# A change to a kernel

A Trainium2 kernel in raw Bass. Each change is traced through the code before it is run; then its result is given, and at the end why.

## The inputs

The reference program's inputs, by name, type and shape:

~~~text
x: float32 [1250, 1024]
src: int32 [20000]
dst: int32 [20000]
edge_weight: float32 [20000]
L0_gnn_wenc: float32 [500, 1024]
L0_gnn_benc: float32 [500]
L0_gnn_wdec: float32 [1024, 500]
L0_gnn_bdec: float32 [1024]
L0_gnn_conv_weight: float32 [500, 500]
L0_gnn_lin_weight: float32 [500, 500]
L0_ffn_rhs: float32 [1024, 1024]
L1_gnn_W1: float32 [1024, 512]
L1_gnn_b1: float32 [512]
L1_gnn_Wg: float32 [4, 1024, 1]
L1_gnn_bg: float32 [4, 1]
L1_ffn_W_r: float32 [1024, 1024]
L1_ffn_W_k: float32 [1024, 1024]
L1_ffn_W_v: float32 [1024, 1024]
L1_ffn_mu_r: float32 [1024]
L1_ffn_mu_k: float32 [1024]
~~~

## The kernel

This version passes the check below. Parts that the changes do not touch are left out, as marked.

~~~python
from contextlib import ExitStack
import concourse.bass as bass
# ... lines 3 to 9 stand in the diff
N, D, E = 1250, 1024, 20000
TN = 125
NT = N // TN
CH = E // TN
EMB = 500
MB = EMB // TN
KD = D // 128
H = 512
STEPS = 4
W = 25
NWIN = N // W
PADN = N + W
HALF = 512
MAGIC = float(3 << 22)
# ... lines 24 to 36 stand in the diff
          Wr_t, Wk_t, Wv_t, mu_r, mu_k, out):
    with ExitStack() as ctx:
        def sem(name):
            return ctx.enter_context(nc.semaphore(name))
# ... lines 41 to 46 stand in the diff
            return at(off, a * b, rows).rearrange("p (a b) -> p a b", b=b)
        edges = tiles(0, 2 * NT, PADN)
        counts = edges[:, NT:2 * NT, :]
        X = tiles(0, NT, D)
# ... lines 51 to 70 stand in the diff
        o_e = o_d + NT * H
        xin = [at(o_e + b * D, D) for b in range(2)]
        y = [at(o_e + (2 + b) * D, D) for b in range(2)]
        convw = tiles(o_e, MB, EMB)
        linw = tiles(o_e + 2 * D, MB, EMB)
        raw1 = [at(o_e + b * D, D, 128) for b in range(2)]
        qtile = at(o_e, D // 2).bitcast(BF16)
        b1_row = at(o_e, H)
        tmp = [at(o_e + D + b * H, H) for b in range(2)]
        o_f = o_e + 4 * D
        bdec_row = at(o_f, D)
        rs_row = at(o_f + D, D, 128)
# ... lines 83 to 89 stand in the diff
        e_f = columns(2, 2).rearrange("p (a c) -> p a c", a=2)
        e_w = columns(4)
        w_part = columns(5, 3).rearrange("p (a c) -> p a c", a=3)
        src_lo, s0, s1, s2, key0, key = (columns(8 + i) for i in range(6))
        base_i = columns(14).bitcast(I32)
        extremes = at(o_d, 2 * CH).rearrange("p (a c) -> p a c", a=2)
        reduced = at(o_d + 2 * CH, 2 * CH).rearrange("p (a c) -> p a c", a=2)
        as_bf16 = at(o_d + 4 * CH, CH // 2).bitcast(BF16)
        lo_hot = at(o_e + 2 * D, SLOTS * 252).bitcast(BF16).rearrange("p (b a s) -> p b a s", b=SLOTS, a=4)
        win_hot = at(o_e + 2 * D + SLOTS * 252, SLOTS * 125).bitcast(BF16).rearrange("p (b w) -> p b w", b=SLOTS)
        wk_off = [o_tail, o_tail + D] + [o_d + 2154 + i * D for i in range(3)] + \
                 [o_e + 2 * D, o_e + 3 * D, o_f + 2 * D]
        wk = [at(o, D, 128) for o in wk_off]
        o_l = o_tail + 2 * D
        wr = tiles(o_l, KD, D, 128)
        wv = tiles(o_l + KD * D, KD, D, 128)
        o_m = o_l + 2 * KD * D
        xl = tiles(o_m, KD, PN + 1, 128)
        xkT = tiles(o_m + 2008, KD, PN, 128)
        xrT = tiles(o_m + 4008, KD, PN, 128)
        kact = tiles(o_m + 6008, KD, PN, 128)
        gate = [at(o_m + 8008 + b * D, D) for b in range(2)]
        yl = [at(o_m + 10056 + b * D, D) for b in range(2)]
        mixt = [at(o_m + 12104 + b * PN, PN, 128) for b in range(2)]
        last_col = at(o_m + 12604, KD, 128)
        prod = tmp
        assert o_m + 12612 <= wk_off[2] and wk_off[4] + D <= o_e + D and o_f + 3 * D <= ARENA
        ident = sb("ident", [128, 128])
        identb = sb("identb", [128, 128], BF16)
        ones = sb("ones", [128, 128])
        iota = sb("iota", [128, NT * W], BF16)
        win_start = sb("win_start", [128, NWIN])
        st = sb("st", [128, 12])
        mv = sb("mv", [128, 2])
        std = sb("std", [128, 1])
        rstd = sb("rstd", [128, 1])
        eps = sb("eps", [128, 1])
        flag = sb("flag", [128, 4])
        npass_i = sb("npass_i", [128, 1], I32)
        benc_c = sb("benc_c", [128, MB])
        deg_c = sb("deg_c", [128, NT])
        dis_c = sb("dis_c", [128, NT])
        amax = sb("amax", [128, 1])
        lscale = sb("lscale", [128, NT])
        linv = sb("linv", [128, 1])
# ... lines 135 to 141 stand in the diff
        def bank(i, n=HALF, rows=TN, o=0):
            return ps[0:rows, i, o:o + n]
        def tile_of(a, t):
            return a[:, bass.ds(t, 1), :].rearrange("p a d -> p (a d)")
        ld_edges, ld_enc, ld_conv, ld_lin, ld_dec = (sem("ld_edges"), sem("ld_enc"), sem("ld_conv"),
                                                       sem("ld_lin"), sem("ld_dec"))
        ld_x = [sem("ld_x0"), sem("ld_x1")]
        ld_X = [sem(f"ld_X{i}") for i in range(len(X_PARTS))]
        ld_raw1 = [sem("ld_raw1_0"), sem("ld_raw1_1")]
        ld_raw2 = [sem("ld_raw2_0"), sem("ld_raw2_1")]
        ld_w1, ld_b1, ld_small, ld_bdec = sem("ld_w1"), sem("ld_b1"), sem("ld_small"), sem("ld_bdec")
        ld_wg = [sem("ld_wg0"), sem("ld_wg1")]
        ld_wk, ld_wr, ld_wv = sem("ld_wk"), sem("ld_wr"), sem("ld_wv")
        consts = sem("consts")
        matrices_zero, plain_ready, part01_ready, part2_ready, deg_rows = (
            sem("matrices_zero"), sem("plain_ready"), sem("part01_ready"), sem("part2_ready"), sem("deg_rows"))
        ln_var, ln_std, ln_step, ln_out = sem("ln_var"), sem("ln_std"), sem("ln_step"), sem("ln_out")
        turned, turned_out = sem("turned"), sem("turned_out")
        prep, prep_max, npass_set, window_set = sem("prep"), sem("prep_max"), sem("npass_set"), sem("window_set")
# ... lines 161 to 167 stand in the diff
                                                    sem("rround"), sem("rq"))
        q_step, q_turned, q_copied = sem("q_step"), sem("q_turned"), sem("q_copied")
# ... lines 170 to 177 stand in the diff
        k_mm, k_relu, k_sq = sem("k_mm"), sem("k_relu"), sem("k_sq")
        r_mm, r_out, v_mm, v_prod, y_out = sem("r_mm"), sem("r_out"), sem("v_mm"), sem("v_prod"), sem("y_out")
        stored = sem("stored")
        x_t = x.rearrange("(t p) d -> p t d", p=TN)
# ... lines 182 to 188 stand in the diff
            sp.dma_start(e_int[:, 0, :], src).then_inc(ld_edges, 16)
            sp.dma_start(e_int[:, 1, :], dst).then_inc(ld_edges, 16)
            sp.dma_start(e_w, edge_w).then_inc(ld_edges, 16)
            for t in range(NT):
# ... lines 193 to 197 left out
            sp.dma_start(bg_row[0:TN, :], bg.partition_broadcast(TN)).then_inc(ld_small, 16)
            sp.dma_start(mu[:, 0, :], mu_k).then_inc(ld_small, 16)
            sp.dma_start(mu[:, 1, :], mu_r).then_inc(ld_small, 16)
# ... lines 201 to 208 left out
            with sp.Fori(0, KD - 1, 2) as k:
                for b in range(2):
                    sp.wait_ge(rmax, k)
                    sp.dma_start(raw1[b], tile_of(rhs_t, k + b)).then_inc(ld_raw1[b], 16)
            sp.wait_ge(mm, NG)
            for i, (t0, k) in enumerate(X_PARTS):
                sp.dma_start(X[:, t0:t0 + k, :], x_t[:, t0:t0 + k, :]).then_inc(ld_X[i], 16)
            with sp.Fori(0, KD - 1, 2) as k:
                for b in range(2):
                    sp.wait_ge(rq, k)
                    sp.dma_start(raw2[b], tile_of(rhs_t, k + b)).then_inc(ld_raw2[b], 16)
            sp.wait_ge(dec_mm, 2 * NT)
            sp.dma_start(w1, W1.rearrange("(k p) m -> p k m", p=128)).then_inc(ld_w1, 16)
            sp.wait_ge(q_turned, NT)
            sp.dma_start(b1_row, b1.partition_broadcast(TN)).then_inc(ld_b1, 16)
            sp.wait_ge(xb_ready, NT)
            sp.dma_start(wg_row[0], Wg[0].partition_broadcast(TN)).then_inc(ld_wg[0], 16)
# ... lines 226 to 238 stand in the diff
                sp.wait_ge(y_out, 2 * t + 2)
                sp.dma_start(tile_of(out_t, t), tile_of(X, t)).then_inc(stored, 16)
            sp.wait_ge(stored, 16 * NT)
        @block.gpsimd
        def _(pool):
            pool.memset(eps[:], EPS).then_inc(consts, 1)
            pool.memset(ones[:], 1.0).then_inc(consts, 1)
            pool.memset(ident[:], 0.0).then_inc(consts, 1)
            pool.memset(identb[:], 0.0).then_inc(consts, 1)
            pool.wait_ge(consts, 4)
            for m in (ident, identb):
# ... lines 250 to 256 left out
            pool.partition_all_reduce(reduced, extremes, TN, bass.bass_isa.ReduceOp.max).then_inc(prep_max, 1)
# ... lines 258 to 261 left out
            with pool.Fori(0, npass) as j:
                with pool.Fori(0, CH - SLOTS + 1, SLOTS) as c:
                    for b in range(SLOTS):
                        pool.wait_ge(plain_ready, j * CH + c + b + 1)
                        pool.tensor_tensor(lo_hot[:, b, 2, 0:TN], lo_hot[:, b, 3, 0:TN],
                                           w_part[:, 2, bass.ds(c + b, 1)].to_broadcast([TN, TN]),
                                           ALU.mult).then_inc(part2_ready, 1)
            pool.wait_ge(edges_done, 1)
            pool.tensor_tensor(deg_sum_rows, counts[:, 0, 0:N], counts[:, 1, 0:N], ALU.add).then_inc(deg_rows, 1)
            for s in range(2, NT):
# ... lines 272 to 278 stand in the diff
            for t in range(NT):
                for i, (t0, _) in enumerate(X_PARTS):
                    if t == t0:
                        pool.wait_ge(ld_X[i], 16)
                pool.tensor_tensor(X[:, t, :], X[:, t, :], bdec_row, ALU.add).then_inc(xb_ready, 1)
                if t < KD:
                    pool.wait_ge(ld_raw2[t % 2], 16 * (t // 2 + 1))
                    pool.tensor_tensor(raw2[t % 2], raw2[t % 2], inv_row, ALU.mult).then_inc(rmul, 1)
            with pool.Fori(0, NT) as t:
# ... lines 288 to 293 stand in the diff
                pool.tensor_tensor(xt, xt, tile_of(gA, t), ALU.add).then_inc(x3_ready, 1)
            with pool.Fori(0, PAIRS) as c:
                for d in range(KD):
                    pool.wait_ge(k_relu, c * KD + d + 1)
                    pool.tensor_tensor(kact[:, d, :], kact[:, d, :], kact[:, d, :], ALU.mult).then_inc(k_sq, 1)
        @block.vector
        def _(dve):
            def stats(xt, n):
                dve.bn_stats(st[0:TN, 0:6], xt[:, 0:HALF]).then_inc(ln_step, 1)
                dve.bn_stats(st[0:TN, 6:12], xt[:, HALF:D]).then_inc(ln_step, 1)
# ... lines 304 to 308 left out
            def normalise(dst_ap, xt):
                dve.tensor_scalar(dst_ap, xt, mv[0:TN, 0:1], rstd[0:TN, :],
                                  ALU.subtract, ALU.mult).then_inc(ln_out, 1)
# ... lines 312 to 320 left out
            then(dve.tensor_scalar(extremes[:, 1, :], e_f[:, 1, :], -1.0, None, ALU.mult))
            then(dve.tensor_scalar(s0, e_f[:, 0, :], 1.0 / TN, 0.5 / TN - 0.5, ALU.mult, ALU.add))
            then(dve.tensor_scalar(s1, s0, MAGIC, None, ALU.add))
# ... lines 324 to 360 left out
            def add_chunk(start, b, i):
# ... lines 362 to 364 left out
                dve.tensor_tensor(window, bank(4 + b, 2 * NT * W).rearrange("p (a w) -> p a w", w=W),
                                  window, ALU.add).then_inc(chunk_added, 1)
            dve.wait_ge(turned, 2 * NT)
            dve.wait_ge(matrices_zero, 2)
            with dve.Fori(0, npass) as j:
                in_pass = [0]
                def step(ins):
                    in_pass[0] += 1
                    ins.then_inc(window_set, 1)
                    dve.wait_ge(window_set, j * 10 + in_pass[0])
# ... lines 375 to 384 left out
                step(dve.tensor_tensor(s0, s0, s2, ALU.mult))
                step(dve.tensor_scalar(key, s0, -1.0, None, ALU.add))
# ... lines 387 to 390 left out
                with dve.Fori(SLOTS, CH - SLOTS + 1, SLOTS) as c:
# ... lines 392 to 405 left out
                    dve.wait_ge(rmax, k)
                    dve.tensor_tensor(rs_row, raw1[k % 2], rs_row, ALU.max).then_inc(rmax, 1)
            dve.wait_ge(deg_sum, 1)
            dve.tensor_scalar(deg_c[0:TN, :], bank(4, NT), 1.0, None, ALU.max).then_inc(deg_col, 1)
# ... lines 410 to 424 stand in the diff
            dve.reciprocal(inv_row, rs_row).then_inc(rscale, 1)
            def round_rhs(k):
                dve.wait_ge(rmul, k + 1)
                dve.tensor_scalar(raw2[k % 2], raw2[k % 2], MAGIC, None, ALU.add).then_inc(rround, 1)
                dve.wait_ge(rround, k + 1)
                dve.tensor_scalar(qR[:, k, :], raw2[k % 2], -MAGIC, None, ALU.add).then_inc(rq, 1)
            for t in range(NT):
                xt = X[:, t, :]
                dve.wait_ge(xb_ready, t + 1)
                for h in range(2):
                    dve.wait_ge(dec_mm, 2 * t + h + 1)
                    xh = xt[:, h * HALF:(h + 1) * HALF]
                    dve.tensor_tensor(xh, bank(2 * (t % 2) + h), xh, ALU.add).then_inc(dec_out, 1)
                dve.wait_ge(dec_out, 2 * t + 2)
                stats(xt, t + NT)
                dve.wait_ge(q_step, 6 * t)
                normalise(y[0], xt)
# ... lines 442 to 445 left out
                dve.tensor_scalar(qscale[0:TN, :], amax[0:TN, :], 1e-12, 1.0 / 127.0, ALU.max, ALU.mult).then_inc(q_step, 1)
# ... lines 447 to 450 left out
                dve.tensor_scalar(y[0], y[0], linv[0:TN, :], MAGIC, ALU.mult, ALU.add).then_inc(q_step, 1)
                dve.wait_ge(q_step, 6 * t + 5)
                dve.wait_ge(q_turned, t)
                dve.tensor_scalar(qtile, y[0], -MAGIC, None, ALU.add).then_inc(q_step, 1)
                if t < KD:
                    round_rhs(t)
            def dot_products(gt, k, t):
                for i, (dot, junk) in enumerate(((dot_a, tmp[0]), (dot_b, tmp[1]))):
                    dve.tensor_tensor_reduce(junk, gt, wg_row[k % 2][:, i * H:(i + 1) * H], 1.0, 0.0,
                                             ALU.mult, ALU.add, dot[0:TN, t:t + 1]).then_inc(dots, 1)
            def integer_tile(t):
                if t > 2:
                    dve.wait_ge(dots, 2 * t - 4)
                for h in range(2):
# ... lines 465 to 467 left out
                    dve.scalar_tensor_tensor(tmp[h], bank(h), lscale[0:TN, t:t + 1],
                                             rs_row[0:TN, h * HALF:(h + 1) * HALF], ALU.mult,
                                             ALU.mult).then_inc(int_scaled, 1)
                    dve.wait_ge(int_scaled, 2 * t + h + 1)
                    xh = X[:, t, h * HALF:(h + 1) * HALF]
                    dve.tensor_tensor(xh, xh, tmp[h], ALU.add).then_inc(x2_ready, 1)
                dve.wait_ge(x2_ready, 2 * t + 2)
                stats(X[:, t, :], t + 2 * NT)
                dve.wait_ge(turned, 2 * NT + 2 * t)
                normalise(y[1], X[:, t, :])
            def graph_input(t):
                dve.wait_ge(g0_mm, t + 1)
                dve.tensor_tensor(gA[:, t, :], bank(4), b1_row, ALU.add).then_inc(g0_out, 1)
                dve.wait_ge(g0_out, t + 1)
                dve.wait_ge(x2_ready, 2 * min(t + 3, NT))
                dve.wait_ge(dots, 2 * t)
                dot_products(gA[:, t, :], 0, t)
            dve.wait_ge(ld_wg[0], 16)
            dve.wait_ge(ld_b1, 16)
            dve.wait_ge(q_step, 6 * NT)
            integer_tile(0)
            integer_tile(1)
            for t in range(2, NT):
                integer_tile(t)
# ... lines 492 to 536 stand in the diff
            def pair_norm(c):
                for b in range(2):
                    xt = X[:, 2 * c + b, :]
                    stats(xt, 2 * c + b + 3 * NT)
                    dve.wait_ge(pair_turned, 4 * c)
                    normalise(yl[b], xt)
            def pair_mix(c):
                for i, (mixed, ready) in enumerate(((xkT, mix_k), (xrT, mix_r))):
# ... lines 545 to 548 left out
                    for k in range(KD):
                        dve.wait_ge(part_mix, 2 * KD * c + i * KD + k + 1)
                        dve.scalar_tensor_tensor(mixed[:, k, :], xl[:, k, 1:PN + 1], mu[:, i, k:k + 1],
                                                 mixt[k % 2], ALU.mult, ALU.add).then_inc(ready, 1)
            def pair_out(c):
                for b in range(2):
                    for h in range(2):
# ... lines 556 to 559 left out
                        dve.tensor_tensor(prod[h], bank(6 + h), gate[b][:, h * HALF:(h + 1) * HALF],
                                          ALU.mult).then_inc(v_prod, 1)
                        dve.wait_ge(v_prod, n + 1)
                        xh = X[:, 2 * c + b, h * HALF:(h + 1) * HALF]
                        dve.tensor_tensor(xh, xh, prod[h], ALU.add).then_inc(y_out, 1)
# ... lines 565 to 572 left out
        def _(act):
            def root(n):
                act.wait_ge(ln_var, n + 1)
                act.activation(std[0:TN, :], mv[0:TN, 1:2], ACT.Sqrt, bias=eps[0:TN, :]).then_inc(ln_std, 1)
            act.wait_ge(consts, 8)
            for t in range(NT):
                root(t)
                for half in range(2):
                    act.wait_ge(turned, 2 * t + half + 1)
                    act.activation(xlnT[:, 4 * half:4 * half + 4, t * TN:(t + 1) * TN],
                                   bank(2 * (t % 2) + half, 4 * TN, 128).rearrange("p (k n) -> p k n", k=4),
                                   ACT.Copy).then_inc(turned_out, 1)
            def weigh(c, b, i):
                act.wait_ge(plain_ready, i + 1)
                for p in range(2):
                    last = act.activation(lo_hot[:, b, p, 0:TN], lo_hot[:, b, 3, 0:TN], ACT.Copy,
                                          scale=w_part[:, p, bass.ds(c, 1)])
                last.then_inc(part01_ready, 1)
            def group_out(n):
                act.wait_ge(mm, n + 1)
                if n < 12:
                    c0, cn = COLS[n // MB]
                    m = n % MB
                    act.activation(hT[:, m, c0:c0 + cn], bank(n % 4, cn), ACT.Sigmoid,
                                   bias=benc_c[0:TN, m:m + 1]).then_inc(mm_out, 1)
# ... lines 598 to 616 left out
            for m in range(MB):
# ... lines 618 to 620 left out
                for i, (c0, cn) in enumerate(COLS):
# ... lines 622 to 626 left out
                    act.activation(houtT[:, m, c0:c0 + cn], bank(n % 4, cn), ACT.Copy).then_inc(mm_out, 1)
                    n += 1
            def q_copy(t):
                act.wait_ge(q_turned, t + 1)
                turned_q = ps[:, 4, :].bitcast(BF16)[:, 0:KD * 126].rearrange("p (k n) -> p k n", k=KD)
                act.activation(qT[:, bass.ds(t, 1), :, :].rearrange("p t k n -> p (t k) n"),
                               turned_q[:, :, 0:TN], ACT.Copy).then_inc(q_copied, 1)
            root(NT)
            with act.Fori(0, NT - 1) as t:
# ... lines 636 to 638 left out
            def x_copy(t):
                for half in range(2):
                    act.wait_ge(g0_mm, t)
                    act.wait_ge(turned, 2 * NT + 2 * t + half + 1)
                    act.activation(xT[:, 4 * half:4 * half + 4, :],
                                   bank(2 + half, 4 * TN, 128).rearrange("p (k n) -> p k n", k=4),
                                   ACT.Copy).then_inc(turned_out, 1)
            act.wait_ge(rq, KD)
            root(2 * NT)
            with act.Fori(0, NT - 1) as t:
# ... lines 649 to 666 stand in the diff
                        act.wait_ge(pair_turned, 4 * c + 2 * b + half + 1)
                        act.activation(xl[:, 4 * half:4 * half + 4, 1 + b * TN:1 + (b + 1) * TN],
                                       bank(2 * b + half, 4 * TN, 128).rearrange("p (k n) -> p k n", k=4),
                                       ACT.Copy).then_inc(pair_copied, 1)
                act.wait_ge(last_kept, c + 1)
                act.activation(xl[:, :, 0], last_col, ACT.Copy).then_inc(col_set, 1)
            def mix_terms(c):
                act.wait_ge(pair_copied, 4 * c + 4)
                act.wait_ge(col_set, c + 1)
                for i, ready in enumerate((mix_k, mix_r)):
                    for k in range(KD):
# ... lines 678 to 683 left out
                        act.activation(mixt[k % 2], xl[:, k, 0:PN], ACT.Copy,
                                       scale=mu[:, 2 + i, k:k + 1]).then_inc(part_mix, 1)
                act.wait_ge(mix_r, KD * c + KD)
                act.activation(last_col, xl[:, :, PN], ACT.Copy).then_inc(last_kept, 1)
            def pair_out(c):
                act.wait_ge(v_mm, 4 * c)
                for d in range(KD):
                    act.wait_ge(k_mm, KD * c + d + 1)
                    act.activation(kact[:, d, :], bank(d % 4, PN, 128), ACT.Relu).then_inc(k_relu, 1)
# ... lines 693 to 711 left out
        def _(pe):
# ... lines 713 to 726 left out
            def chunk_product(b, i):
# ... lines 728 to 733 left out
                pe.matmul(bank(4 + b, NT * W, TN, NT * W), lo_hot[:, b, 3, 0:TN], win_hot[:, b, :],
                          start=False, stop=True, skip_group_check=True).then_inc(chunk_sum, 1)
            def dense_product(i):
                if i < 12 * KD:
# ... lines 738 to 745 left out
                    last = pe.matmul(bank(n % 4, cn), wenc[:, k, m * TN:(m + 1) * TN],
                                     xlnT[:, k, c0:c0 + cn], start=(k == 0), stop=(k == KD - 1))
                    if k == KD - 1:
                        last.then_inc(mm, 1)
                else:
# ... lines 751 to 757 left out
                    last = pe.matmul(bank(n % 4, EMB), hT[:, k, t * TN:(t + 1) * TN], convw[:, k, :],
                                     start=(k == 0), stop=(k == MB - 1))
                    if k == MB - 1:
                        last.then_inc(mm, 1)
# ... lines 762 to 769 left out
            with pe.If(npass > 1):
                with pe.Fori(1, npass) as j:
                    with pe.Fori(0, CH - SLOTS + 1, SLOTS) as c:
# ... lines 773 to 775 left out
            def degrees():
                pe.wait_ge(deg_rows, NT - 1)
                for t in range(NT):
# ... lines 779 to 790 stand in the diff
            for m in range(MB):
                for i, (c0, cn) in enumerate(COLS):
                    pe.wait_ge(mm_out, n - 3)
                    for s in range(NT):
                        pe.matmul(bank(n % 4, cn), h2[:, s, m * TN:(m + 1) * TN],
# ... lines 796 to 798 left out
                    for k in range(MB):
                        last = pe.matmul(bank(n % 4, cn), linw[:, k, m * TN:(m + 1) * TN], hT[:, k, c0:c0 + cn],
                                         start=False, stop=(k == MB - 1))
                    last.then_inc(mm, 1)
# ... lines 803 to 810 stand in the diff
                    pe.wait_ge(q_copied, t)
                for f in range(KD):
                    last = pe.transpose(ps[:, 4, :].bitcast(BF16)[:, f * 126:f * 126 + TN],
                                        qtile[:, f * 128:(f + 1) * 128], identb[0:TN, 0:TN])
                last.then_inc(q_turned, 1)
            pe.wait_ge(ld_dec, 16)
            pe.wait_ge(mm_out, NG)
            for t in range(NT):
                for h in range(2):
                    if t >= 2:
                        pe.wait_ge(dec_out, 2 * (t - 2) + h + 1)
                    for k in range(MB):
                        last = pe.matmul(bank(2 * (t % 2) + h), houtT[:, k, t * TN:(t + 1) * TN],
                                         wdec[:, k, h * HALF:(h + 1) * HALF], start=(k == 0), stop=(k == MB - 1))
                    last.then_inc(dec_mm, 1)
# ... lines 826 to 828 left out
            def integer_product(t):
                pe.wait_ge(q_copied, t + 1)
                pe.wait_ge(int_scaled, 2 * t)
                for h in range(2):
                    for k in range(KD):
                        lhs = qT[:, bass.ds(t, 1), k, :].rearrange("p t n -> p (t n)")
                        last = pe.matmul(bank(h), lhs, qR[:, k, h * HALF:(h + 1) * HALF],
                                         start=(k == 0), stop=(k == KD - 1))
                    last.then_inc(int_mm, 1)
            def graph_input(t):
                pe.wait_ge(turned_out, 2 * NT + 2 * t + 2)
                pe.wait_ge(g0_out, t)
                for k in range(KD):
                    last = pe.matmul(bank(4), xT[:, k, :], w1[:, k, :], start=(k == 0), stop=(k == KD - 1))
                last.then_inc(g0_mm, 1)
# ... lines 844 to 853 left out
            with pe.Fori(2, NT) as t:
                integer_product(t)
                graph_input(t - 2)
                turn_x(t - 1)
# ... lines 858 to 886 stand in the diff
                    turn(yl[b], (2 * b, 2 * b + 1), pair_turned)
            def pair_products(c, more):
                pe.wait_ge(pair_copied, 4 * c + 4)
                for d in range(KD):
                    if d >= 4:
                        pe.wait_ge(k_relu, KD * c + d - 3)
                    for k in range(KD):
                        if d == 0:
                            pe.wait_ge(mix_k, KD * c + k + 1)
                        last = pe.matmul(bank(d % 4, PN, 128), wk[k][:, d * 128:(d + 1) * 128], xkT[:, k, :],
                                         start=(k == 0), stop=(k == KD - 1))
                    last.then_inc(k_mm, 1)
                for b in range(2):
                    for h in range(2):
                        pe.wait_ge(r_out, 4 * c + max(2 * b + h - 1, 0))
                        for k in range(KD):
                            if b == 0 and h == 0:
                                pe.wait_ge(mix_r, KD * c + k + 1)
                            last = pe.matmul(bank(4 + h), xrT[:, k, b * TN:(b + 1) * TN],
                                             wr[:, k, h * HALF:(h + 1) * HALF], start=(k == 0), stop=(k == KD - 1))
                        last.then_inc(r_mm, 1)
# ... lines 908 to 910 left out
                for b in range(2):
                    for h in range(2):
                        pe.wait_ge(v_prod, 4 * c + max(2 * b + h - 1, 0))
                        for d in range(KD):
                            if b == 0 and h == 0:
                                pe.wait_ge(k_sq, KD * c + d + 1)
                            last = pe.matmul(bank(6 + h), kact[:, d, b * TN:(b + 1) * TN],
                                             wv[:, d, h * HALF:(h + 1) * HALF], start=(d == 0), stop=(d == KD - 1))
                        last.then_inc(v_mm, 1)
            pe.wait_ge(g_out, STEPS * NT)
            turn_pair(0)
            pe.wait_ge(ld_wk, 16 * KD)
# ... lines 923 to 955 left out
~~~

## The check

Each version is built for the chip and then run in the instruction-level simulator with its race detector on. The run must end, and the outputs must be finite and agree with the reference within bounds. A version can fail by a data race, a semaphore race, a deadlock, NaN or inf, wrong values, a read of memory that it has not written, or a refusal by the build. The simulator fills memory that was never written with NaN and refuses most reads of bytes that still belong to an earlier tile.

## Change 1, to the kernel above

~~~diff
--- before.py
+++ after.py
@@ -3,7 +3,9 @@
 from concourse import mybir
 F32 = mybir.dt.float32
 BF16 = mybir.dt.bfloat16
+F32R = mybir.dt.float32r
 I32 = mybir.dt.int32
+I16 = mybir.dt.int16
 ALU = mybir.AluOpType
 ACT = mybir.ActivationFunctionType
 AX = mybir.AxisListType
@@ -24,13 +26,15 @@
 EPS = 1e-5
 COLS = [(0, 418), (418, 416), (834, 416)]
 PACK = 2048
+RING = 5
+PARTS = 3 * NT
 SLOTS = 4
 DENSE = 3 * MB * KD + NT * MB
 X_PARTS = [(0, 1), (1, 2), (3, 7)]
 GROUPS = [(0, 4), (4, 4), (8, 2)]
 PAIRS = NT // 2
 PN = 2 * TN
-ARENA = 52350
+ARENA = 52360
 def group_end(n):
     return KD * min(n + 1, 12) + MB * max(n + 1 - 12, 0)
 def build(nc, x, src, dst, edge_w, wenc_t, benc, wdec_t, bdec, conv, lin_t, rhs, W1, b1, Wg, bg,
@@ -41,6 +45,11 @@
         def sb(name, shape, dt=F32):
             return ctx.enter_context(nc.sbuf_tensor(name, shape, dt))
         arena = sb("arena", [128, ARENA])
+        arena_base = nc.sbuf_base - 4 * ARENA
+        def own(name, off, shape, dt=F32R):
+            return nc.alloc_sbuf_tensor_at(name, shape, dt, offset=arena_base + 4 * off)
+        def aligned(off):
+            return -(-off // 8) * 8
         def at(off, n, rows=TN):
             return arena[0:rows, off:off + n]
         def tiles(off, a, b, rows=TN):
@@ -51,20 +60,27 @@
         o_tail = NT * D
         raw2 = [at(o_tail + b * D, D, 128) for b in range(2)]
         xT = tiles(o_tail, KD, TN, 128)
-        o_a = 2 * NT * PADN
+        o_a = aligned(2 * NT * PADN)
         xlnT = tiles(o_a, KD, N, 128)
         h2 = tiles(o_a, NT, EMB)
         qT = at(o_a, NT * KD * TN // 2, 128).bitcast(BF16).rearrange("p (t k n) -> p t k n", t=NT, k=KD)
-        gB = tiles(o_a, NT, H)
-        o_b = o_a + NT * H
+        counts16 = at(NT * PADN, NT * N // 2).bitcast(I16).rearrange("p (s n) -> p s n", n=N)
+        g_lo = own("g_lo", NT * PADN + NT * N // 2, [128, NT, H])
+        g_hi = own("g_hi", o_a, [128, NT, H])
+        o_b = aligned(o_a + NT * H)
         houtT = tiles(o_b, MB, N)
         gA = tiles(o_b, NT, H)
-        o_c = o_b + NT * H
+        state = own("state", o_b, [128, NT, H], F32)
+        o_c = aligned(o_b + NT * H)
         wenc = tiles(o_c, KD, EMB, 128)
         wdec = tiles(o_c, MB, D)
         w1 = tiles(o_c, KD, H, 128)
-        mring = tiles(o_c, NT, 4 * TN)
-        diag = tiles(o_c + NT * 4 * TN, NT, TN)
+        m_scratch = own("m_scratch", o_c, [128, RING, 4 * TN], F32)
+        o_hi = aligned(o_c + RING * 4 * TN)
+        o_lo = aligned(o_hi + RING * 4 * TN)
+        m_hi = own("m_hi", o_hi, [128, RING, 4 * TN])
+        m_lo = own("m_lo", o_lo, [128, RING, 4 * TN])
+        diag = tiles(o_lo + RING * 4 * TN, NT, TN)
         o_d = o_c + KD * H
         hT = tiles(o_d, MB, N)
         qR = at(o_d, KD * D // 2, 128).bitcast(BF16).rearrange("p (k n) -> p k n", k=KD)
@@ -83,7 +99,7 @@
         inv_row = at(o_f + 2 * D, D, 128)
         wg_row = [at(o_f + b * D, D) for b in range(2)]
         deg_sum_rows = at(o_f + 2 * D, N)
-        dis_diags = tiles(o_f + 2 * D, NT, TN)
+        first_counts = at(o_f + 2 * D, N // 2).bitcast(I16)
         def columns(i, k=1):
             return at(o_f + i * CH, k * CH)
         e_int = columns(0, 2).bitcast(I32).rearrange("p (a c) -> p a c", a=2)
@@ -135,7 +151,7 @@
         qscale = sb("qscale", [128, 1])
         dot_a = sb("dot_a", [128, NT])
         dot_b = sb("dot_b", [128, NT])
-        bias_b = sb("bias_b", [128, NT])
+        bias_b = sb("bias_b", [128, STEPS * NT])
         bg_row = sb("bg_row", [128, STEPS])
         mu = sb("mu", [128, 4, KD])
         ps = ctx.enter_context(nc.psum_tensor("ps", [128, 8, HALF], F32))
@@ -161,7 +177,7 @@
         hot_ready, chunk_sum, chunk_added, edges_done = (sem("hot_ready"), sem("chunk_sum"), sem("chunk_added"),
                                                          sem("edges_done"))
         deg_sum, deg_col, deg_root, dis_set = sem("deg_sum"), sem("deg_col"), sem("deg_root"), sem("dis_set")
-        dis_diag, dis_row, norm_set = sem("dis_diag"), sem("dis_row"), sem("norm_set")
+        counts_set = sem("counts_set")
         mm, mm_out = sem("mm"), sem("mm_out")
         dec_mm, dec_out, xb_ready = sem("dec_mm"), sem("dec_out"), sem("xb_ready")
         rabs, rmax, rmax_all, rscale, rmul, rround, rq = (sem("rabs"), sem("rmax"), sem("rmax_all"), sem("rscale"), sem("rmul"),
@@ -170,8 +186,9 @@
         int_mm, int_scaled, x2_ready = sem("int_mm"), sem("int_scaled"), sem("x2_ready")
         g0_mm, g0_out, g0_added, dots = sem("g0_mm"), sem("g0_out"), sem("g0_added"), sem("dots")
         bias_set, diag_set, a_row, tanh_out = sem("bias_set"), sem("diag_set"), sem("a_row"), sem("tanh_out")
-        m_set, slot_free, g_mm, g_out, x3_ready = (sem("m_set"), sem("slot_free"), sem("g_mm"), sem("g_out"),
-                                                   sem("x3_ready"))
+        m_set, hi_set, lo_set, g_hi_set, g_lo_set = (sem("m_set"), sem("hi_set"), sem("lo_set"), sem("g_hi_set"),
+                                                     sem("g_lo_set"))
+        slot_free, g_mm, g_out, x3_ready = sem("slot_free"), sem("g_mm"), sem("g_out"), sem("x3_ready")
         mu_set, part_mix, mix_k, mix_r = sem("mu_set"), sem("part_mix"), sem("mix_k"), sem("mix_r")
         last_kept, pair_turned, pair_copied, col_set = (sem("last_kept"), sem("pair_turned"), sem("pair_copied"),
                                                         sem("col_set"))
@@ -182,7 +199,8 @@
         out_t = out.rearrange("(t p) d -> p t d", p=TN)
         rhs_t = rhs.rearrange("(k p) n -> p k n", p=128)
         NG = 12 + NT + 12
-        NM = STEPS * len(GROUPS) * NT
+        NM = STEPS * PARTS
+        part_list = [(g, t0, cnt, s) for g, (t0, cnt) in enumerate(GROUPS) for s in range(NT)]
         block = ctx.enter_context(nc.Block())
         @block.sync
         def _(sp):
@@ -226,13 +244,15 @@
             sp.wait_ge(int_scaled, 2 * NT)
             sp.dma_start(wg_row[1], Wg[1].partition_broadcast(TN)).then_inc(ld_wg[1], 16)
             sp.wait_ge(g0_out, NT)
-            for k in range(KD):
+            for k in (0, 1, 5, 6, 7):
                 sp.dma_start(wk[k], Wk_t[k * 128:(k + 1) * 128, :]).then_inc(ld_wk, 16)
             for k in range(2, STEPS):
                 sp.wait_ge(dots, 2 * NT * (k - 1))
                 sp.dma_start(wg_row[k % 2], Wg[k].partition_broadcast(TN)).then_inc(ld_wg[k % 2], 16)
             sp.wait_ge(slot_free, NM)
             sp.wait_ge(g_out, STEPS * NT)
+            for k in (2, 3, 4):
+                sp.dma_start(wk[k], Wk_t[k * 128:(k + 1) * 128, :]).then_inc(ld_wk, 16)
             sp.dma_start(wr, Wr_t.rearrange("(k p) m -> p k m", p=128)).then_inc(ld_wr, 16)
             sp.dma_start(wv, Wv_t.rearrange("(k p) m -> p k m", p=128)).then_inc(ld_wv, 16)
             with sp.Fori(0, NT) as t:
@@ -272,7 +292,7 @@
                 pool.wait_ge(deg_rows, s - 1)
                 pool.tensor_tensor(deg_sum_rows, deg_sum_rows, counts[:, s, 0:N], ALU.add).then_inc(deg_rows, 1)
             pool.wait_ge(rmax, KD)
-            pool.wait_ge(dis_row, 1)
+            pool.wait_ge(counts_set, 2)
             pool.partition_all_reduce(inv_row, rs_row, 128, bass.bass_isa.ReduceOp.absmax).then_inc(rmax_all, 1)
             pool.wait_ge(ld_bdec, 16)
             pool.wait_ge(rscale, 2)
@@ -288,6 +308,12 @@
                 pool.wait_ge(g0_out, t + 1)
                 xt = X[:, bass.ds(t, 1), 0:H].rearrange("p a d -> p (a d)")
                 pool.tensor_tensor(xt, xt, tile_of(gA, t), ALU.add).then_inc(g0_added, 1)
+            with pool.Fori(0, STEPS) as k:
+                for p, (g, t0, cnt, s) in enumerate(part_list):
+                    m = slice(0, cnt * TN)
+                    pool.wait_ge(hi_set, k * PARTS + p + 1)
+                    pool.tensor_tensor(m_lo[0:TN, p % RING, m], m_scratch[0:TN, p % RING, m],
+                                       m_hi[0:TN, p % RING, m].bitcast(F32), ALU.subtract).then_inc(lo_set, 1)
             with pool.Fori(0, NT) as t:
                 pool.wait_ge(g_out, (STEPS - 1) * NT + t + 1)
                 xt = X[:, bass.ds(t, 1), H:D].rearrange("p a d -> p (a d)")
@@ -410,15 +436,12 @@
             dve.wait_ge(deg_root, 1)
             dve.reciprocal(dis_c[0:TN, :], deg_c[0:TN, :]).then_inc(dis_set, 1)
             dve.wait_ge(dis_set, 1)
-            for t in range(NT):
-                dve.tensor_scalar(dis_diags[:, t, :], ident[0:TN, 0:TN], dis_c[0:TN, t:t + 1], None,
-                                  ALU.mult).then_inc(dis_diag, 1)
-            dve.wait_ge(dis_row, 1)
-            for g, (t0, k) in enumerate(GROUPS):
-                with dve.Fori(0, NT) as s:
-                    part = counts[:, bass.ds(s, 1), t0 * TN:(t0 + k) * TN].rearrange("p a n -> p (a n)")
-                    dve.scalar_tensor_tensor(part, part, dis_c[0:TN, bass.ds(s, 1)], bank(5 + g, k * TN),
-                                             ALU.mult, ALU.mult).then_inc(norm_set, 1)
+            dve.tensor_copy(first_counts, counts[:, 0, 0:N]).then_inc(counts_set, 1)
+            dve.wait_ge(counts_set, 1)
+            dve.tensor_copy(counts16[:, 0, :], first_counts).then_inc(counts_set, 1)
+            for t in range(1, NT):
+                dve.wait_ge(counts_set, t + 1)
+                dve.tensor_copy(counts16[:, t, :], counts[:, t, 0:N]).then_inc(counts_set, 1)
             dve.wait_ge(rmax_all, 1)
             dve.tensor_scalar(rs_row, inv_row, 1e-12, 1.0 / 127.0, ALU.max, ALU.mult).then_inc(rscale, 1)
             dve.wait_ge(rscale, 1)
@@ -492,45 +515,60 @@
                 graph_input(t - 2)
             graph_input(NT - 2)
             graph_input(NT - 1)
-            dve.wait_ge(ld_small, 48)
-            for k in range(STEPS):
-                g_in, g_next = (gA, gB) if k % 2 == 0 else (gB, gA)
-                def matrix_parts(g):
-                    t0, cnt = GROUPS[g]
-                    with dve.Fori(0, NT) as s:
-                        dve.wait_ge(tanh_out, s + (k * len(GROUPS) + g) * NT + 1)
-                        m = mring[:, bass.ds(s, 1), 0:cnt * TN].rearrange("p a n -> p (a n)")
-                        c = counts[:, bass.ds(s, 1), t0 * TN:(t0 + cnt) * TN].rearrange("p a n -> p (a n)")
-                        dve.tensor_tensor(m, m, c, ALU.mult).then_inc(m_set, 1)
-                def new_state(g):
-                    t0, cnt = GROUPS[g]
-                    for t in range(t0, t0 + cnt):
-                        if t < t0 + cnt - 1:
-                            dve.wait_ge(g_mm, k * (NT - len(GROUPS)) + t - g + 1)
-                        else:
-                            dve.wait_ge(slot_free, (k * len(GROUPS) + g + 1) * NT)
-                        dve.tensor_tensor(g_next[:, t, :], bank(t % 5), g_in[:, t, :], ALU.add).then_inc(g_out, 1)
-                    if k + 1 < STEPS:
-                        for t in range(t0, t0 + cnt):
-                            dve.wait_ge(g_out, k * NT + t + 1)
-                            dve.wait_ge(dots, 2 * ((k + 1) * NT + t))
-                            dot_products(g_next[:, t, :], k + 1, t)
-                dve.wait_ge(dots, 2 * NT * (k + 1))
-                dve.tensor_scalar(bias_b[0:TN, :], dot_b[0:TN, :], bg_row[0:TN, k:k + 1], None,
+            def bias_and_diag(k, t0, cnt):
+                dve.wait_ge(dots, 2 * (NT * k + t0 + cnt))
+                dve.tensor_scalar(bias_b[0:TN, k * NT + t0:k * NT + t0 + cnt], dot_b[0:TN, t0:t0 + cnt], bg_row[0:TN, k:k + 1], None,
                                   ALU.add).then_inc(bias_set, 1)
-                with dve.Fori(0, NT) as t:
-                    dve.tensor_scalar(tile_of(diag, t), ident[0:TN, 0:TN], dot_a[0:TN, bass.ds(t, 1)], None,
+                for t in range(t0, t0 + cnt):
+                    dve.tensor_scalar(diag[:, t, :], ident[0:TN, 0:TN], dot_a[0:TN, t:t + 1], None,
                                       ALU.mult).then_inc(diag_set, 1)
-                matrix_parts(0)
-                matrix_parts(1)
+            def matrix_part(k, p):
+                g, t0, cnt, s = part_list[p]
+                dve.wait_ge(tanh_out, k * PARTS + p + 1)
+                m = m_scratch[0:TN, p % RING, 0:cnt * TN]
+                dve.tensor_tensor(m, m, counts16[:, s, t0 * TN:(t0 + cnt) * TN], ALU.mult).then_inc(m_set, 1)
+            def low_state(k, t):
+                dve.wait_ge(g_hi_set, k * NT + t + 1)
+                dve.scalar_tensor_tensor(g_lo[0:TN, t, :], state[0:TN, t, :], dis_c[0:TN, t:t + 1],
+                                         g_hi[0:TN, t, :].bitcast(F32), ALU.mult, ALU.subtract).then_inc(g_lo_set, 1)
+            def new_state(k, g):
+                t0, cnt = GROUPS[g]
+                if k == 0 and g == 0:
+                    dve.wait_ge(g0_added, NT)
+                for t in range(t0, t0 + cnt):
+                    if t < t0 + cnt - 1:
+                        dve.wait_ge(g_mm, k * (NT - len(GROUPS)) + t - g + 1)
+                    else:
+                        dve.wait_ge(slot_free, k * PARTS + (g + 1) * NT)
+                    dve.scalar_tensor_tensor(gA[:, t, :], bank(t % 5), dis_c[0:TN, t:t + 1], gA[:, t, :],
+                                             ALU.mult, ALU.add).then_inc(g_out, 1)
+            def next_inputs(k, g):
+                t0, cnt = GROUPS[g]
                 if k + 1 < STEPS:
                     dve.wait_ge(ld_wg[(k + 1) % 2], 16 * ((k + 1) // 2 + 1))
-                if k == 1:
-                    dve.wait_ge(g0_added, NT)
-                new_state(0)
-                matrix_parts(2)
-                new_state(1)
-                new_state(2)
+                    for t in range(t0, t0 + cnt):
+                        dve.wait_ge(g_out, k * NT + t + 1)
+                        dve.wait_ge(dots, 2 * ((k + 1) * NT + t))
+                        dot_products(gA[:, t, :], k + 1, t)
+                    bias_and_diag(k + 1, t0, cnt)
+            dve.wait_ge(ld_small, 48)
+            for t0, cnt in GROUPS:
+                bias_and_diag(0, t0, cnt)
+            for k in range(STEPS):
+                for p in range(PARTS):
+                    if p < NT:
+                        low_state(k, p)
+                    matrix_part(k, p)
+                    if p == RING - 1 and k:
+                        new_state(k - 1, 2)
+                        next_inputs(k - 1, 2)
+                    if p == NT + RING - 1:
+                        new_state(k, 0)
+                        next_inputs(k, 0)
+                    if p == 2 * NT + RING - 1:
+                        new_state(k, 1)
+                next_inputs(k, 1)
+            new_state(STEPS - 1, 2)
             dve.wait_ge(x3_ready, NT)
             dve.tensor_scalar(mu[:, 2:4, :], mu[:, 0:2, :], -1.0, 1.0, ALU.mult, ALU.add).then_inc(mu_set, 1)
             dve.memset(last_col, 0.0).then_inc(last_kept, 1)
@@ -649,18 +687,35 @@
                 root(t + 2 * NT + 1)
                 x_copy(t)
             x_copy(NT - 1)
-            with act.Fori(0, STEPS) as k:
-                act.wait_ge(bias_set, k + 1)
-                act.wait_ge(a_row, k + 1)
-                for g, (t0, cnt) in enumerate(GROUPS):
-                    with act.Fori(0, NT) as s:
-                        if g == 0:
-                            act.wait_ge(slot_free, k * (len(GROUPS) * NT))
-                        else:
-                            act.wait_ge(slot_free, k * (len(GROUPS) * NT) + (g - 1) * NT + s + 1)
-                        m = mring[:, bass.ds(s, 1), 0:cnt * TN].rearrange("p a n -> p (a n)")
-                        act.activation(m, bank(5 + g, cnt * TN), ACT.Tanh,
-                                       bias=bias_b[0:TN, bass.ds(s, 1)]).then_inc(tanh_out, 1)
+            def high_part(k, p, first):
+                m = slice(0, part_list[p][2] * TN)
+                if p >= RING or not first:
+                    act.wait_ge(slot_free, k * PARTS + p - RING + 1)
+                act.wait_ge(m_set, k * PARTS + p + 1)
+                act.activation(m_hi[0:TN, p % RING, m], m_scratch[0:TN, p % RING, m], ACT.Copy).then_inc(hi_set, 1)
+            def step(k, first):
+                for p, (g, t0, cnt, s) in enumerate(part_list):
+                    if g == 0:
+                        if not first:
+                            act.wait_ge(g_out, k * NT + s - NT + 1)
+                            act.wait_ge(slot_free, k * PARTS + s - NT + 1)
+                        act.activation(g_hi[0:TN, s, :], state[0:TN, s, :], ACT.Copy,
+                                       scale=dis_c[0:TN, s:s + 1]).then_inc(g_hi_set, 1)
+                        for i, (first_source, _) in enumerate(GROUPS):
+                            if s == first_source:
+                                act.wait_ge(bias_set, k * len(GROUPS) + i + 1)
+                    if s == 0:
+                        act.wait_ge(a_row, k * len(GROUPS) + g + 1)
+                    if p >= RING or not first:
+                        act.wait_ge(lo_set, k * PARTS + p - RING + 1)
+                    act.activation(m_scratch[0:TN, p % RING, 0:cnt * TN], bank(5 + g, cnt * TN), ACT.Tanh,
+                                   bias=bias_b[0:TN, k * NT + s:k * NT + s + 1]).then_inc(tanh_out, 1)
+                    if p:
+                        high_part(k, p - 1, first)
+                high_part(k, PARTS - 1, first)
+            act.wait_ge(g0_out, NT)
+            for k in range(STEPS):
+                step(k, k == 0)
             def pair_copy(c):
                 for b in range(2):
                     for half in range(2):
@@ -779,12 +834,6 @@
                     last = pe.matmul(bank(4, 1, TN, t), deg_sum_rows[:, t * TN:(t + 1) * TN], ones[0:TN, 0:1],
                                      start=True, stop=True, skip_group_check=True)
                 last.then_inc(deg_sum, 1)
-            def root_rows():
-                pe.wait_ge(dis_diag, NT)
-                for t in range(NT):
-                    last = pe.matmul(bank(5 + t // 4, TN, TN, (t % 4) * TN), ones[0:TN, 0:TN],
-                                     dis_diags[:, t, :], start=True, stop=True, skip_group_check=True)
-                last.then_inc(dis_row, 1)
             pe.wait_ge(edges_done, 1)
             n = 12 + NT
             pe.wait_ge(mm_out, n)
@@ -803,8 +852,6 @@
                     n += 1
                     if (m, i) == (1, 0):
                         degrees()
-                    if (m, i) == (1, 2):
-                        root_rows()
             def turn_q(t):
                 pe.wait_ge(q_step, 6 * t + 6)
                 if t:
@@ -858,29 +905,46 @@
             graph_input(NT - 2)
             turn_x(NT - 1)
             graph_input(NT - 1)
+            def target_row(k, g, first):
+                t0, cnt = GROUPS[g]
+                pe.wait_ge(diag_set, k * NT + t0 + cnt)
+                if not first:
+                    pe.wait_ge(tanh_out, (k - 1) * PARTS + (g + 1) * NT)
+                for d in range(cnt):
+                    last = pe.matmul(bank(5 + g, TN, TN, d * TN), ones[0:TN, 0:TN], diag[:, t0 + d, :],
+                                     start=True, stop=True, skip_group_check=True)
+                last.then_inc(a_row, 1)
+            def group_sums(k, g, first):
+                t0, cnt = GROUPS[g]
+                for s in range(NT):
+                    slot = (g * NT + s) % RING
+                    pe.wait_ge(lo_set, k * PARTS + g * NT + s + 1)
+                    if g == 0:
+                        pe.wait_ge(g_lo_set, k * NT + s + 1)
+                    for d in range(cnt):
+                        t = t0 + d
+                        if s == 0 and (t >= 5 or not first):
+                            pe.wait_ge(g_out, k * NT + t - 4)
+                        m = slice(d * TN, (d + 1) * TN)
+                        for i, (lhs, rhs_s) in enumerate(((m_hi, g_hi), (m_hi, g_lo), (m_lo, g_hi))):
+                            last = pe.matmul(bank(t % 5), lhs[0:TN, slot, m], rhs_s[0:TN, s, :],
+                                             start=(s == 0 and i == 0), stop=(s == NT - 1 and i == 2))
+                        if s == NT - 1 and d < cnt - 1:
+                            last.then_inc(g_mm, 1)
+                    last.then_inc(slot_free, 1)
             pe.wait_ge(g0_out, NT)
-            with pe.Fori(0, STEPS, 2) as k2:
-                for i in range(2):
-                    k = k2 + i
-                    g_in = (gA, gB)[i]
-                    pe.wait_ge(diag_set, k * NT + NT)
-                    pe.wait_ge(tanh_out, k * (len(GROUPS) * NT))
-                    for t in range(NT):
-                        last = pe.matmul(bank(5 + t // 4, TN, TN, (t % 4) * TN), ones[0:TN, 0:TN], diag[:, t, :],
-                                         start=True, stop=True, skip_group_check=True)
-                    last.then_inc(a_row, 1)
-                    for g, (t0, cnt) in enumerate(GROUPS):
-                        for s in range(NT):
-                            pe.wait_ge(m_set, k * (len(GROUPS) * NT) + g * NT + s + 1)
-                            for d in range(cnt):
-                                t = t0 + d
-                                if s == 0 and t >= 5:
-                                    pe.wait_ge(g_out, k * NT + t - 4)
-                                last = pe.matmul(bank(t % 5), mring[:, s, d * TN:(d + 1) * TN], g_in[:, s, :],
-                                                 start=(s == 0), stop=(s == NT - 1))
-                                if s == NT - 1 and d < cnt - 1:
-                                    last.then_inc(g_mm, 1)
-                            last.then_inc(slot_free, 1)
+            for g in range(len(GROUPS)):
+                target_row(0, g, True)
+            group_sums(0, 0, True)
+            group_sums(0, 1, True)
+            with pe.Fori(1, STEPS) as k:
+                target_row(k, 0, False)
+                group_sums(k - 1, 2, False)
+                target_row(k, 1, False)
+                group_sums(k, 0, False)
+                target_row(k, 2, False)
+                group_sums(k, 1, False)
+            group_sums(STEPS - 1, 2, False)
             def turn_pair(c):
                 for b in range(2):
                     pe.wait_ge(ln_out, 2 * c + 3 * NT + b + 1)
~~~

### Trace

1. The diff, hunk by hunk.
- Dtypes F32R and I16, RING=5, PARTS=30, ARENA 52360.
- `arena_base`, `own`, `aligned`.
- Layout: counts16, g_lo, g_hi, state (over gA), m_scratch, m_hi, m_lo, diag; gB and mring go; first_counts replaces dis_diags.
- bias_b grows to 40 columns.
- Semaphores: counts_set, hi_set, lo_set, g_hi_set, g_lo_set in; dis_diag, dis_row, norm_set out. NM = 120.
- SP: wk 2, 3, 4 load late. Pool: waits counts_set 2; a new m_lo loop.
- DVE: int16 conversion; the graph steps rewritten, gA updated in place.
- ACT: g_hi, tanh and m_hi in a five-slot ring. PE: root_rows removed; target_row and group_sums with three F32R products.

2. Layout in fp32 words. counts is 12750..25500, counts16 12750..19000, g_lo 19000..24120. o_a=25504, g_hi to 30624; gA/state 30624..35744; o_c=35744. m_scratch ends at 38244, m_hi is 38248..40748, m_lo 40752..43252, diag to 44502. o_d=39840, o_e=44960, o_f=49056, and o_f+3D=52128 is under 52360. The assert has o_m+12612=41284 against wk_off[2]=41994, and 45066 against 45984. Both hold.

3. Does SBUF still hold it? The arena is 209440 bytes. The small tensors, each rounded to 32 bytes, come to: ident, identb, ones, iota, win_start 2016; st 64; seven of 32, 224; deg_c and dis_c 128; amax 32; lscale 64; linv and qscale 64; dot_a and dot_b 128; bias_b 160; bg_row 32; mu 128. That is 3040, total 212480. The Trainium skill's SBUF page gives about 208 KiB usable, so a few hundred bytes remain. 209440 is a multiple of 32, so `nc.sbuf_base - 4 * ARENA` lands on the arena start even with such rounding.

4. Does the in-place int16 conversion eat its own input? Relative to 12750, row t writes 625t..625t+625 and reads 1275t..1275t+1250. Row 0 would overlap itself; it goes through first_counts. Row 1 writes 625..1250 and reads from 1275. Row 2 writes 1250..1875 over row 1, whose copy is complete by `wait_ge(counts_set, t + 1)`=3. Row 9 waits 10. The counts are edge multiplicities from the plain one-hot, so int16 holds them. first_counts lies on deg_sum_rows, read by PE until deg_sum, which DVE waited for. Pool writes inv_row there only at counts_set 2, when first_counts has been read.

5. Count 11 is never waited for, yet row 9 is read by matrix_part. DVE later meets `wait_ge(rscale, 1)` after its own later instruction, and the skill's TensorE page calls the VectorE queue strict FIFO; that completion covers the copies, long before the first matrix_part.

6. Algebra after normalisation is removed: source scaling sits in g_hi/g_lo through dis_c[s], target scaling in `bank(t % 5), dis_c[0:TN, t:t + 1], gA[:, t, :]`. The product equals the old D·C·D form. hi·hi + hi·lo + lo·hi omits only lo·lo, which is tiny.

7. First writes of the aliased buffers. g_hi lies over qT, m_scratch over w1, m_hi over w1 and qR, m_lo and diag over qR. ACT waits `g0_out, NT`; that follows g0_mm 10, and PE matmuls complete in order, so the integer products are finished. The diag writes follow dots 8 and x2_ready 20. The tanh follows a_row, behind all graph_input work.

8. Ring at k=0: tanh 0..4 need no slot. tanh 5 waits lo_set 1, so Pool, ACT and DVE have finished with scratch slot 0. high_part(5) waits slot_free 1, so PE has read m_hi and m_lo slot 0; Pool's m_lo write follows hi_set 6. At k=1, p=0: lo_set 26 frees slot 0 (part 25), as 30 is a multiple of 5. Last, k=3, p=29: lo_set 115, slot_free 115, part 24 of step 3 in both cases, slot 4.

9. Can g_hi or gA be overwritten early? For k=1, s=0 ACT waits g_out 1 and slot_free 21: state 0 is new and group 2 has used source 0. s=9 waits g_out 10 and slot_free 30. DVE's g_lo write waits for the matching g_hi_set and inherits that. new_state(k,0) runs at p=14, after low_state 0..9, each behind ACT's read; Pool's read of gA is closed by `g0_added, NT`.

10. PSUM banks. group_sums(1,0), s=0, t=3 waits g_out 9: bank 3 last held tile 8 of step 0, the ninth output. t=0 waits 6, tile 5 in bank 0. In group 1, t=4 waits 10 (tile 9, bank 4) and t=5 waits 11 (tile 0 of the new step). target_row(1,0) waits tanh_out 10 before rewriting bank 5; groups 1 and 2 wait 20 and 30. In the first trip g0_out 10 clears banks 0, 1 and 4, and turned_out clears 2 and 3. Each accumulation starts once and owns its bank.

11. Is there a cycle? PE at k=1: target_row(1,0) needs diag_set 14, set at DVE step 0, p=14, which needs slot_free 10 from group_sums(0,0), issued earlier. group_sums(0,2) needs g_out 4 and 5; the latter comes at p=24, after tanh 24, before which ACT met high_part(22) with slot_free 18. PE has supplied that. target_row(1,1) needs diag_set 18, given after p=29. group_sums(1,0) needs g_out 9, given at step 1, p=4: tanh 4 there needs lo_set 30, and high_part(1,2) slot_free 28, both from step 0. ACT at s=8 needs bias_set 6, from the same p=4. group_sums(1,1) needs g_out 11 at p=14; before tanh 14 stands high_part(12), slot_free 38, from group 0. target_row(1,2) needs diag_set 20, p=4. No circle.

12. Counters: g_mm rises 3+3+1=7 per step; tile 8 at k=0 waits 7, tile 0 waits 1, tile 4 waits 4. dots waits run 2((k+1)·10+t) in tile order. wg for index 3 waits dots 40, reached at step 1, p=4, and is used at step 2, p=14. Rewriting diag for group 0 at p=14 follows a tanh whose a_row wait covers the old read; groups 1 and 2 likewise. slot_free ends at 120, g_out at 40.

13. Late DMA loads: wk[2..4] cover 41994..45066, over m_lo, diag and old b1_row; slot_free 120 and g_out 40 precede them. ld_wk still totals 128. The early wk 0, 1, 5, 6, 7 touch xT, raw2, y and inv_row, which are dead at g0_out 10.

14. Operand rules. All F32R products have both sides F32R and N=512, one bank. Pool touches SBUF only. DVE's new_state has one PSUM input. Mixed fp32 and int16 in tensor_tensor converts on load. The Trainium skill does not say whether an F32R stationary operand of 125 columns has further limits, nor how overlapping named tensors are treated; nothing printed contradicts either.

15. Weighing: no ordering fault, cycle or layout clash appears. The riskiest access is PE's read of m_hi/m_lo against their reuse, closed by `act.wait_ge(slot_free, k * PARTS + p - RING + 1)`. What remains is the builder's view of F32R and of the tight space. The forecast is that it passes.

Verdict before the run: it passes the check (chance of passing: 77 in 100).

### Result

The version read memory that it had not written, or went out of bounds.

~~~text
RuntimeError: Attempt to read data for sbuf tensor state_51 (id: 9) accessed memory that's potentially conflicting with
  - arena (line 46, 
~~~

## Trying a fix

The message names a read through `state`; its id 9 is that tensor's, and line 46 goes with `arena`. The text is cut after that, so no address is shown. `state` and `gA` both start at `o_b`, but no printed instruction writes `state`. `graph_input` fills `gA`, and `new_state` updates `gA`, a view of `arena`. After `g0_out` reaches 10, ACT's `g_hi` copy reads those bytes as `state`, so they still belong to `arena`; `low_state` would do the same. The added line `state = own("state", o_b, [128, NT, H], F32)` set this off. More waiting cannot change the owner: reader and writer must use one tensor. Reading `gA` is the smaller repair, since its writers and other readers already use it. The other `own` buffers are written under their own names before they are read.

~~~diff
--- before.py
+++ after.py
@@ -71,5 +71,4 @@
         houtT = tiles(o_b, MB, N)
         gA = tiles(o_b, NT, H)
-        state = own("state", o_b, [128, NT, H], F32)
         o_c = aligned(o_b + NT * H)
         wenc = tiles(o_c, KD, EMB, 128)
@@ -530,5 +529,5 @@
             def low_state(k, t):
                 dve.wait_ge(g_hi_set, k * NT + t + 1)
-                dve.scalar_tensor_tensor(g_lo[0:TN, t, :], state[0:TN, t, :], dis_c[0:TN, t:t + 1],
+                dve.scalar_tensor_tensor(g_lo[0:TN, t, :], gA[:, t, :], dis_c[0:TN, t:t + 1],
                                          g_hi[0:TN, t, :].bitcast(F32), ALU.mult, ALU.subtract).then_inc(g_lo_set, 1)
             def new_state(k, g):
@@ -700,5 +699,5 @@
                             act.wait_ge(g_out, k * NT + s - NT + 1)
                             act.wait_ge(slot_free, k * PARTS + s - NT + 1)
-                        act.activation(g_hi[0:TN, s, :], state[0:TN, s, :], ACT.Copy,
+                        act.activation(g_hi[0:TN, s, :], gA[:, s, :], ACT.Copy,
                                        scale=dis_c[0:TN, s:s + 1]).then_inc(g_hi_set, 1)
                         for i, (first_source, _) in enumerate(GROUPS):
~~~

Both reads now go through the view that wrote the bytes, with the same 125 rows, 512 columns and fp32 type. Offsets and space do not change, and the `g_out` and `g_hi_set` waits still order the copies and updates. The remaining risk is a fault hidden behind this early stop, such as an ownership rule for the other overlapping tensors or a race in the later graph steps. Their first writes and waits look sound, so passing is likely. Chance of passing: 82 in 100.

The patched version passed the check.

The pass confirms that reads through `gA` satisfy the check; it was not run on a chip. The patch only quiets the check: the program does the same work on the same bytes, with addresses, waits and arithmetic as before. It gives up only the second name `state`. The two read edits were not tested apart. The other place to mend is the writers and remaining readers of `gA`, which could all use `state` instead.

## Why change 1 failed

The deciding rule stands in the check's own text: the simulator refuses most reads of bytes that still belong to an earlier tile. As the runs bear out, ownership here goes by tensor and not by address alone, so a completed write under another name does not suffice. Before the change, `gA` and `gB` were both views of `arena`, and the graph steps wrote and read them through that one tensor.

On a chip. Only the checker objects to this; by the code and the pages no harm to the result on a chip follows (not run).

The trace in hindsight. Step 14 went wrong. It closed the aliasing question with "nor how overlapping named tensors are treated; nothing printed contradicts either". The check's own text did bear on it.

Step 2 had already written "gA/state 30624..35744", and step 9 treated the two as one buffer. Neither asked under which name the bytes were last written. Listing the writers would have shown that `state` appears only as an input, in `low_state` and in ACT's `step`. By contrast `g_hi`, `g_lo`, `m_scratch`, `m_hi` and `m_lo` are each written under their own name before being read.

Step 15 then repeated the miss: it found no layout clash and named the reuse of `m_hi` and `m_lo` as the riskiest access.

Step 5 reached a conclusion that holds. A wait for `counts_set` 11 is not printed, but the step rests on the completion of a later instruction in the same in-order queue, which `wait_ge(rscale, 1)` waits for. The patched version keeps those lines and passes.

To carry over. When a change places a second named tensor over part of an existing one, list for each name its writers and its first read. A read under a name that never wrote those bytes, while another tensor still holds them, can be refused by this simulator even if address, order and dtype all agree.
